# A change to a kernel

A Trainium2 kernel in raw Bass. Each change is traced through the code before it is run; then its result is given, and at the end why.

## The inputs

The reference program's inputs, by name, type and shape:

~~~text
x: float32 [10000, 768]
src: int32 [20000]
dst: int32 [20000]
L0_gnn_W0: float32 [768, 768]
L0_gnn_al0: float32 [12, 64]
L0_gnn_ar0: float32 [12, 64]
L0_gnn_b0: float32 [768]
L0_gnn_W1: float32 [768, 768]
L0_gnn_al1: float32 [12, 64]
L0_gnn_ar1: float32 [12, 64]
L0_gnn_b1: float32 [768]
L0_gnn_W2: float32 [768, 768]
L0_gnn_al2: float32 [1, 768]
L0_gnn_ar2: float32 [1, 768]
L0_gnn_b2: float32 [768]
L1_gnn_W1: float32 [1024, 768]
L1_gnn_att_src1: float32 [8, 128]
L1_gnn_att_dst1: float32 [8, 128]
L1_gnn_b1: float32 [1024]
L1_gnn_W2: float32 [768, 1024]
L1_gnn_att_src2: float32 [1, 768]
L1_gnn_att_dst2: float32 [1, 768]
L1_gnn_b2: float32 [768]
~~~

## The kernel

This version passes the check below. Parts that the changes do not touch are left out, as marked.

~~~python
from contextlib import ExitStack
import concourse.bass as bass
from concourse import mybir
ALU = mybir.AluOpType
ACT = mybir.ActivationFunctionType
F32 = mybir.dt.float32
I32 = mybir.dt.int32
AX = mybir.AxisListType.X
P = 128
NODES = 10000
TILES = (NODES + P - 1) // P
ROWS = TILES * P
EDGES = 20000
EC = (EDGES + P - 1) // P
EPAD = EC * P
D = 768
DW = 1024
SLOPE = 0.2
LN_EPS = 1e-5
FAR = 1 << 20
NONE = -2e30
FLOOR = -1e30
BUCKETS = 8
RING = 4
START, LEN, SELF, NODE, SRC = 0, 1, 2, 3, 4
ROW = 8
STEPS, FURTHER = TILES, 2 * TILES + 1
ZMAX = 1044
class Layer:
    def __init__(self, din, heads, dim, eps, residual):
        self.din, self.heads, self.dim = din, heads, dim
        self.out = heads * dim
        self.kc = din // P
        self.groups = 2 if self.out == D else 3
        self.width = -(-(self.out + 2 * heads) // (2 * self.groups)) * 2 * self.groups
        self.cols = self.width // self.groups
        self.eps, self.residual = eps, residual
LAYERS = [Layer(D, 12, 64, 1e-30, True), Layer(D, 12, 64, 1e-30, True), Layer(D, 1, 768, 1e-30, True),
          Layer(D, 8, 128, 1e-16, False), Layer(DW, 1, 768, 1e-16, False)]
AFTER = ["elu", "elu", "norm_x", "relu", "norm_y"]
class Tile:
    def __init__(self, t, par, use):
        self.t, self.par, self.use = t, par, use
    def ahead(self):
        return Tile(self.t + 1, 1 - self.par, self.use + self.par)
    def back(self, n):
        if (self.par + n) % 2 == self.par:
            return Tile(self.t - n, self.par, self.use - n // 2)
        if self.par == 1:
            return Tile(self.t - n, 0, self.use - (n - 1) // 2)
        return Tile(self.t - n, 1, self.use - (n + 1) // 2)
def tile_loop(eng, body, peel, tail=0):
    for t in range(peel):
        body(Tile(t, t % 2, t // 2))
    pairs = (TILES - peel - tail) // 2
    with eng.Fori(0, pairs) as i:
        for k in range(2):
            par = (peel + k) % 2
            body(Tile(i * 2 + (peel + k), par, i + (peel + k) // 2))
    for t in range(peel + 2 * pairs, TILES):
        body(Tile(t, t % 2, t // 2))
LAST = Tile(TILES - 1, (TILES - 1) % 2, (TILES - 1) // 2)
USES = [(TILES + 1) // 2, TILES // 2]
def gat_program(nc, x_tiles, x_rows, dst_ext, src_ext, edge_no, node_rows, ident_in, before_in,
                weights, lefts, rights, biases, out):
    with ExitStack() as ctx:
        def sb(name, shape, dt=F32):
            return ctx.enter_context(nc.sbuf_tensor(name, shape, dt))
        def sem(name):
            return ctx.enter_context(nc.semaphore(name))
        z_dram = [nc.dram_tensor(f"z{a}_rows", (ROWS, L.width), F32).ap() for a, L in enumerate(LAYERS)]
        y_dram = nc.dram_tensor("y_rows", (ROWS, D), F32).ap()
        node_tab = nc.dram_tensor("node_tab", (ROWS, ROW), I32).ap()
        place_tab = nc.dram_tensor("place_tab", (ROWS, ROW), I32).ap()
# ... lines 75 to 77 left out
        acc = sb("acc", [P, DW])
        prod = sb("prod", [P, 2, DW])
# ... lines 80 to 83 left out
        bias = sb("bias", [P, DW])
        resid = sb("resid", [P, 2, D])
        normed = sb("normed", [P, 2, D])
        ident = sb("ident", [P, P])
        before = sb("before", [P, P])
# ... lines 89 to 101 left out
        idx_tab = sb("idx_tab", [P, TILES, 4], I32)
        mask_tab = sb("mask_tab", [P, TILES, 2])
        len_tab = sb("len_tab", [P, TILES, 2])
        sched = sb("sched", [P, 3 * TILES + 3], I32)
        slots = sb("slots", [P, 4])
        gidx = sb("gidx", [P, 2, 4], I32)
        sidx = sb("sidx", [P, 2, 1], I32)
        yidx = sb("yidx", [P, 2, 1], I32)
# ... lines 110 to 122 left out
        w_s = sb("w_s", [P, 2, 12])
# ... lines 124 to 128 left out
        xslot = sb("xslot", [P, 2])
        xmask = sb("xmask", [P, 2])
        stats = sb("stats", [P, 2, 6])
        mean_var = sb("mean_var", [P, 2])
        rstd = sb("rstd", [P, 2])
        leftright = [own_nb[:, 0], own_nb[:, 1], extra, h, resid]
        onehot = normed[:, 0, 0:BUCKETS * TILES]
        running = normed[:, 1, 0:BUCKETS * TILES]
        zeros = acc[:, 0:EC]
        across = acc[:, 2 * P:7 * P]
        most = scans[:, 0:2, :].rearrange("p q c -> p (q c)")
# ... lines 140 to 145 left out
        zps = ctx.enter_context(nc.psum_tensor("zps", [P, 2, 3, 512], F32))
        tps = ctx.enter_context(nc.psum_tensor("tps", [P, 1024], F32))
# ... lines 148 to 151 left out
        x_in = [sem(f"x_in{i}") for i in range(2)]
        z0_out = [sem(f"z0_out{i}") for i in range(2)]
        bias_in = sem("bias_in")
        schain = sem("schain")
        wchain = sem("wchain")
        chain = sem("chain")
        xchain = sem("xchain")
# ... lines 159 to 162 left out
        achain = sem("achain")
# ... lines 164 to 190 left out
        acc_ready = sem("acc_ready")
        elu_ready = sem("elu_ready")
        rstd_ready = sem("rstd_ready")
        h_ready = sem("h_ready")
        normed_ready = sem("normed_ready")
# ... lines 196 to 202 left out
        def alone(eng):
            eng.sem_inc(waits_met, 1)
        def heads_of(ap, L):
            return ap.rearrange("p (h d) -> p h d", h=L.heads)
        def over_dim(ap, L):
            return ap.unsqueeze(2).to_broadcast([P, L.heads, L.dim])
        @block.sync
        def _(sp):
# ... lines 211 to 217 left out
            def load_weights(a):
                L = LAYERS[a]
                sp.dma_start(w_sb[a][:, :, 0:L.out], weights[a].rearrange("(c p) n -> p c n", p=P)).then_inc(w_in[a], 16)
                sp.dma_start(leftright[a][:, 0, 0:L.out], lefts[a].to_broadcast([P, L.out])).then_inc(w_in[a], 16)
                sp.dma_start(leftright[a][:, 1, 0:L.out], rights[a].to_broadcast([P, L.out])).then_inc(w_in[a], 16)
            def load_bias(a):
                L = LAYERS[a]
                sp.dma_start(bias[:, 0:L.out], biases[a].to_broadcast([P, L.out])).then_inc(bias_in, 16)
# ... lines 226 to 229 left out
            def store_z0(T):
                sp.wait_ge(z_ready, T.t + 1)
                sp.dma_start(z_dram[0].rearrange("(t p) n -> t p n", p=P)[bass.ds(T.t, 1)].rearrange("t p n -> (t p) n"),
                             zout[:, T.par, 0:LAYERS[0].width]).then_inc(z0_out[T.par], 16)
            def move(T):
                if not (isinstance(T.t, int) and T.t < 2):
                    sp.wait_ge(mm_done, T.t - 1)
                sp.dma_start(hT[:, T.par, 0:D], x_tiles[bass.ds(T.t, 1)].rearrange("t p n -> (t p) n")).then_inc(x_in[T.par], 16)
                if not (isinstance(T.t, int) and T.t < 2):
                    store_z0(T.back(2))
# ... lines 240 to 246 left out
        def _(pe):
            def products(a, T):
                L = LAYERS[a]
                for g in range(L.groups):
                    for c in range(L.kc):
                        mm = pe.matmul(zps[:, T.par, g, 0:L.cols], hT[:, T.par, c * P:(c + 1) * P],
                                       w_sb[a][:, c, g * L.cols:(g + 1) * L.cols],
                                       start=(c == 0), stop=(c == L.kc - 1))
                mm.then_inc(mm_done, 1)
            def first_layer(T):
                pe.wait_ge(x_in[T.par], (T.use + 1) * 16)
                if not (isinstance(T.t, int) and T.t < 2):
                    pe.wait_ge(z_ready, T.t - 1)
                products(0, T)
# ... lines 261 to 288 left out
            for a in range(1, 5):
                L = LAYERS[a]
                base = (a - 1) * TILES
                def turn_h(T):
                    pe.wait_ge(h_ready, T.t + base + 1)
                    if not (isinstance(T.t, int) and T.t + base == 0):
                        pe.wait_ge(hT_ready, T.t + base)
                    for c in range(L.kc):
                        src = normed if AFTER[a - 1] == "norm_x" else h
                        turn = pe.transpose(tps[:, c * P:(c + 1) * P], src[:, T.par, c * P:(c + 1) * P], ident[:])
                    turn.then_inc(turned, 1)
                def multiply(T):
                    pe.wait_ge(hT_ready, T.t + base + 1)
                    pe.wait_ge(z_ready, T.t + a * TILES - 1)
                    products(a, T)
                def step(T):
                    turn_h(T)
                    if not isinstance(T.t, int):
                        multiply(T.back(1))
# ... lines 308 to 310 left out
        def _(act):
            def take_z(a, T):
                L = LAYERS[a]
                act.wait_ge(mm_done, T.t + a * TILES + 1)
                act.activation(zout[:, T.par, 0:L.width].rearrange("p (g n) -> p g n", g=L.groups),
                               zps[:, T.par, 0:L.groups, 0:L.cols], ACT.Copy).then_inc(z_ready, 1)
            def first_layer(T):
                if not (isinstance(T.t, int) and T.t < 2):
                    act.wait_ge(z0_out[T.par], T.use * 16)
                take_z(0, T)
            tile_loop(act, first_layer, 3)
            act.wait_ge(tables_ready, 1)
            for a in range(5):
                L = LAYERS[a]
                base = a * TILES
                total = act.value_load(sched[0:1, STEPS + TILES:STEPS + TILES + 1], min_val=0, max_val=EDGES)
                step_base = total * a
                def weigh(T):
                    act.wait_ge(dif_ready, T.t + base + 1)
                    act.activation(p_s[:, T.par, :, 0:L.heads], dif[:, T.par, :, 0:L.heads], ACT.Exp).then_inc(exp_ready, 1)
                def weigh_extra(T):
                    n = act.value_load(sched[0:1, bass.ds(T.t, 1)], min_val=0, max_val=EDGES)
                    done = act.value_load(sched[0:1, bass.ds(T.t + STEPS, 1)], min_val=0, max_val=EDGES)
                    with act.If(n > 0):
                        with act.Fori(0, n) as j:
                            act.wait_ge(xdif_ready, step_base + done + j + 1)
                            act.activation(xp_s[:, :, 0:L.heads], xdif[:, :, 0:L.heads], ACT.Exp).then_inc(xexp_ready, 1)
                def finish(T):
                    if AFTER[a] == "elu":
                        elus = (a * TILES + T.t)
                        act.wait_ge(acc_ready, elus + 1)
                        act.activation(relus[:, 0:D], acc[:, 0:D], ACT.Relu, scale=-1.0).then_inc(achain, 1)
                        act.wait_ge(achain, elus + 1)
                        act.activation(expo[:, 0:D], relus[:, 0:D], ACT.Exp, scale=-1.0).then_inc(elu_ready, 1)
                    if AFTER[a].startswith("norm"):
                        norms = (TILES * (1 if a == 4 else 0)) + T.t
                        act.wait_ge(acc_ready, 2 * TILES + norms + 1)
                        act.activation(rstd[:, 0:1], mean_var[:, 1:2], ACT.Ln).then_inc(achain, 1)
                        act.wait_ge(achain, 2 * TILES + norms + 1)
                        act.activation(rstd[:, 1:2], rstd[:, 0:1], ACT.Exp, scale=-0.5).then_inc(rstd_ready, 1)
                def take_h(T):
                    M = LAYERS[a + 1]
                    act.wait_ge(turned, T.t + base + 1)
                    act.wait_ge(mm_done, T.t + (a + 1) * TILES - 1)
                    if AFTER[a] == "relu":
                        act.activation(hT[:, T.par, 0:M.din], tps[:, 0:M.din], ACT.Relu).then_inc(hT_ready, 1)
                    else:
                        act.activation(hT[:, T.par, 0:M.din], tps[:, 0:M.din], ACT.Copy,
                                       bias=-1.0 if AFTER[a] == "elu" else 0.0).then_inc(hT_ready, 1)
                def free_and_take_z(T, first_two):
                    if not first_two:
                        act.wait_ge(z_out[T.par], (USES[T.par] * a + T.use) * 16)
                    take_z(a + 1, T)
                def step(T):
                    weigh_extra(T)
                    finish(T)
                    if not (isinstance(T.t, int) and T.t == TILES - 1):
                        weigh(T.ahead())
                    if a < 4:
                        take_h(T)
                        if not (isinstance(T.t, int) and T.t < 2):
                            free_and_take_z(T.back(2), isinstance(T.t, int) and T.t < 4)
                weigh(Tile(0, 0, 0))
                tile_loop(act, step, 4, 1)
                if a < 4:
                    free_and_take_z(LAST.back(1), False)
                    free_and_take_z(LAST, False)
        @block.gpsimd
        def _(pool):
            def scatter(ncols, before_cols, table):
                def column(c, j):
                    pool.wait_ge(staged, c + before_cols + 1)
                    alone(pool)
                    pool.indirect_dma_start(
                        out=table, out_offset=bass.IndirectOffsetOnAxis(ap=stage[:, j, ROW:ROW + 1], axis=0),
                        in_=stage[:, j, 0:ROW], in_offset=None, bounds_check=ROWS - 1, oob_is_err=False,
                    ).then_inc(ring_out[j], 16)
# ... lines 388 to 402 left out
            def rows_of(table, target, index, signal):
                pool.indirect_dma_start(
                    out=target, out_offset=None, in_=table,
                    in_offset=bass.IndirectOffsetOnAxis(ap=index, axis=0),
                    bounds_check=ROWS - 1, oob_is_err=False).then_inc(signal, 16)
            def to_rows(table, source, index, signal):
                pool.indirect_dma_start(
                    out=table, out_offset=bass.IndirectOffsetOnAxis(ap=index, axis=0),
                    in_=source, in_offset=None, bounds_check=ROWS - 1, oob_is_err=False).then_inc(signal, 16)
            for a in range(5):
                L = LAYERS[a]
# ... lines 414 to 420 left out
                        pool.wait_ge(z_out[i], 16 * USES[i] * a)
                    if a == 4:
                        pool.wait_ge(y_out[i], 16 * USES[i])
                total = pool.value_load(sched[0:1, STEPS + TILES:STEPS + TILES + 1], min_val=0, max_val=EDGES)
                further = pool.value_load(sched[0:1, FURTHER + TILES:FURTHER + TILES + 1], min_val=0, max_val=EDGES)
                step_base, further_base = total * a, further * a
                def fetch(T):
                    if isinstance(T.t, int) and T.t < 2:
                        if a:
                            pool.wait_ge(rows_used, base)
                    else:
                        pool.wait_ge(rows_used, T.t + base - 1)
                        alone(pool)
                    pool.tensor_copy(gidx[:, T.par, :], idx_tab[:, bass.ds(T.t, 1), :].rearrange("p t k -> p (t k)")).then_inc(gcopied, 1)
                    pool.tensor_copy(glen[:], len_tab[:, bass.ds(T.t, 1), :].rearrange("p t k -> p (t k)")).then_inc(gcopied, 1)
                    pool.tensor_copy(gslot[:], slots[:, 2:4]).then_inc(gcopied, 1)
                    pool.wait_ge(gcopied, (T.t + base + 1) * 3)
                    alone(pool)
                    for k in range(2):
                        rows_of(z_dram[a], own_nb[:, T.par, k, 0:L.width], gidx[:, T.par, k:k + 1], gathered[T.par])
                    if norm:
                        rows_of(x_rows if a == 2 else y_dram, resid[:, T.par, :], gidx[:, T.par, 0:1], gathered[T.par])
                def fetch_extra(T):
                    n = pool.value_load(sched[0:1, bass.ds(T.t, 1)], min_val=0, max_val=EDGES)
                    done = pool.value_load(sched[0:1, bass.ds(T.t + STEPS, 1)], min_val=0, max_val=EDGES)
                    done_further = pool.value_load(sched[0:1, bass.ds(T.t + FURTHER, 1)], min_val=0, max_val=EDGES)
                    with pool.If(n > 0):
                        pool.wait_ge(extra_used, step_base + done + 1)
                        alone(pool)
                        for k in range(2):
                            rows_of(z_dram[a], extra[:, k, 0:L.width], gidx[:, T.par, 2 + k:3 + k], extra_in)
                    with pool.If(n > 1):
                        with pool.Fori(1, n) as j:
                            g = further_base + done_further + j - 1
                            pool.tensor_scalar(gfar[:], gslot[:], glen[:, 0:1], float(FAR), ALU.is_ge, ALU.mult).then_inc(gchain, 1)
                            pool.tensor_scalar(gedge_f[:], gslot[:], glen[:, 1:2], None, ALU.add).then_inc(gchain, 1)
                            pool.memset(gsrc[:], FAR).then_inc(gchain, 1)
                            pool.wait_ge(gchain, g * 6 + 3)
                            alone(pool)
                            pool.tensor_tensor(gedge_f[:], gedge_f[:], gfar[:], ALU.add).then_inc(gchain, 1)
                            pool.tensor_scalar(gslot[:], gslot[:], 2.0, None, ALU.add).then_inc(gchain, 1)
                            pool.wait_ge(gchain, g * 6 + 5)
                            alone(pool)
                            pool.tensor_copy(gedge[:], gedge_f[:]).then_inc(gchain, 1)
                            pool.wait_ge(gchain, g * 6 + 6)
                            alone(pool)
                            for k in range(2):
                                pool.indirect_dma_start(
                                    out=gsrc[:, k:k + 1], out_offset=None, in_=src_ext.rearrange("(n o) -> n o", o=1),
                                    in_offset=bass.IndirectOffsetOnAxis(ap=gedge[:, k:k + 1], axis=0),
                                    bounds_check=EDGES - 1, oob_is_err=False).then_inc(src_in, 16)
                            pool.wait_ge(src_in, g * 32 + 32)
                            alone(pool)
                            pool.wait_ge(extra_used, step_base + done + j + 1)
                            alone(pool)
                            for k in range(2):
                                rows_of(z_dram[a], extra[:, k, 0:L.width], gsrc[:, k:k + 1], extra_in)
                            pool.wait_ge(extra_in, (step_base + done + j) * 32 + 32)
                            alone(pool)
                def spread_z(T):
                    pool.wait_ge(z_ready, T.t + base + TILES + 1)
                    alone(pool)
                    pool.tensor_copy(sidx[:, T.par, :], idx_tab[:, bass.ds(T.t, 1), 0:1].rearrange("p t k -> p (t k)")).then_inc(scopied, 1)
                    pool.wait_ge(scopied, T.t + base + 1)
                    alone(pool)
                    to_rows(z_dram[a + 1], zout[:, T.par, 0:LAYERS[a + 1].width], sidx[:, T.par, :], z_out[T.par])
                def spread_y(T):
                    pool.wait_ge(normed_ready, T.t + norms + 1)
                    alone(pool)
                    pool.tensor_copy(yidx[:, T.par, :], idx_tab[:, bass.ds(T.t, 1), 0:1].rearrange("p t k -> p (t k)")).then_inc(ycopied, 1)
                    pool.wait_ge(ycopied, T.t + norms + 1)
                    alone(pool)
                    to_rows(y_dram if a == 2 else out, normed[:, T.par, :], yidx[:, T.par, :], y_out[T.par])
                def step(T):
                    fetch(T)
                    fetch_extra(T)
                    if norm and not (isinstance(T.t, int) and T.t < 1):
                        spread_y(T.back(1))
                    if a < 4 and not (isinstance(T.t, int) and T.t < 3):
                        spread_z(T.back(3))
                tile_loop(pool, step, 3)
                if norm:
                    spread_y(LAST)
                if a < 4:
                    for n in (2, 1, 0):
                        spread_z(LAST.back(n))
            for i in range(2):
                pool.wait_ge(y_out[i], 16 * 2 * USES[i])
        @block.vector
        def _(dve):
            chained = [0]
            def link(ins):
                ins.then_inc(chain, 1)
                chained[0] += 1
                dve.wait_ge(chain, chained[0])
# ... lines 516 to 518 left out
            link(dve.memset(carried[:], 0.0))
            for k in range(4):
                link(dve.memset(slots[:, k:k + 1], float(k + 1)))
            for a, L in enumerate(LAYERS):
                used = L.out + 2 * L.heads
                if used < L.width:
                    link(dve.memset(w_sb[a][:, :, used:L.width], 0.0))
# ... lines 526 to 561 left out
            def wlink(ins, at):
                ins.then_inc(wchain, 1)
                dve.wait_ge(wchain, at)
            def score_columns(a):
                L = LAYERS[a]
# ... lines 567 to 578 left out
                def column(c, j, turn):
                    if not (isinstance(turn, int) and turn == 0):
                        dve.wait_ge(ring_out[j], turn * 16)
                    dve.tensor_copy(stage[:, j, :], source[:, bass.ds(c, 1), :].rearrange("p t k -> p (t k)")).then_inc(staged, 1)
# ... lines 583 to 631 left out
            dve.wait_ge(lens_turned, 1)
            dve.tensor_reduce(most[0:TILES, 0:1], tps[0:TILES, 0:P], AX, ALU.max).then_inc(most_ready, 1)
            dve.wait_ge(most_turned, 1)
            link(dve.memset(sched[:], 0))
            link(dve.memset(most[0:1, :], 0.0))
            link(dve.tensor_copy(sched[0:1, 0:TILES], tps[0:1, 512:512 + TILES]))
            link(dve.tensor_scalar(sched[0:1, 0:TILES], sched[0:1, 0:TILES], 1, None, ALU.logical_shift_right))
            link(dve.tensor_copy(most[0:1, 0:TILES], sched[0:1, 0:TILES]))
            link(dve.tensor_tensor_scan(most[0:1, STEPS + 1:STEPS + 1 + TILES], one_row[0:1, 0:TILES], most[0:1, 0:TILES],
                                        0.0, ALU.mult, ALU.add))
# ... lines 642 to 649 left out
            for a in range(5):
                L = LAYERS[a]
                H = L.heads
                norm = AFTER[a].startswith("norm")
                base = a * TILES
                rows_a = 3 if norm else 2
                total = dve.value_load(sched[0:1, STEPS + TILES:STEPS + TILES + 1], min_val=0, max_val=EDGES)
                step_base = total * a
                per_tile = [0]
                dve.wait_ge(bias_in, 16 * (a + 1))
                def weighted(target, rows, weight, add):
                    if H == 1:
                        if add:
                            return [lambda: dve.scalar_tensor_tensor(target, rows, weight, target, ALU.mult, ALU.add)]
                        return [lambda: dve.tensor_scalar(target, rows, weight, None, ALU.mult)]
                    if not add:
                        return [lambda: dve.tensor_tensor(heads_of(target, L), heads_of(rows, L), over_dim(weight, L), ALU.mult)]
                    return [lambda: dve.tensor_tensor(heads_of(prod[:, 0, 0:L.out], L), heads_of(rows, L), over_dim(weight, L), ALU.mult),
                            lambda: dve.tensor_tensor(target, target, prod[:, 0, 0:L.out], ALU.add)]
                def pair(ap):
                    return ap.unsqueeze(1).to_broadcast([P, 2, H])
                total_ = acc[:, 0:L.out]
                def own_er(T):
                    return own_nb[:, T.par, 0, L.out + H:L.out + 2 * H]
                def linker(signal, start, here):
                    def link(ins):
                        ins.then_inc(signal, 1)
                        here[0] += 1
                        dve.wait_ge(signal, start + here[0])
                    return link
                def scores(T):
                    here = [0]
                    link = linker(schain, (T.t + base) * 4, here)
                    dve.wait_ge(gathered[T.par], (T.use * rows_a + (rows_before[T.par] + rows_a)) * 16)
                    rows = own_nb[:, T.par]
                    e = e_s[:, :, 0:H]
                    link(dve.tensor_tensor(e, rows[:, :, L.out:L.out + H], pair(own_er(T)), ALU.add))
                    link(dve.scalar_tensor_tensor(e, e, SLOPE, e, ALU.mult, ALU.max))
                    link(dve.tensor_tensor(e, e, mask_tab[:, bass.ds(T.t, 1), :].rearrange("p t k -> p (t k)").unsqueeze(2).to_broadcast([P, 2, H]), ALU.add))
                    link(dve.scalar_tensor_tensor(m_s[:, T.par, 0:H], e_s[:, 0, 0:H], FLOOR, e_s[:, 1, 0:H], ALU.max, ALU.max))
                    assert here[0] == 4
                    dve.tensor_tensor(dif[:, T.par, :, 0:H], e, pair(m_s[:, T.par, 0:H]), ALU.subtract).then_inc(dif_ready, 1)
                def sums(T, link):
                    rows = own_nb[:, T.par]
                    link(dve.tensor_copy(xslot[:], slots[:, 0:2]))
                    dve.wait_ge(exp_ready, T.t + base + 1)
                    p2 = p_s[:, T.par, :, 0:H]
                    link(dve.scalar_tensor_tensor(den[:, 0, 0:H], p2[:, 0, :], L.eps, p2[:, 1, :], ALU.add, ALU.add))
                    link(dve.reciprocal(rden[:, 0:H], den[:, 0, 0:H]))
                    link(dve.tensor_tensor(w_s[:, :, 0:H], p2, pair(rden[:, 0:H]), ALU.mult))
                    if L.residual:
                        link(dve.tensor_scalar(w_s[:, 0, 0:H], w_s[:, 0, 0:H], 1.0, None, ALU.add))
                    if H == 1:
                        link(dve.scalar_tensor_tensor(total_, rows[:, 0, 0:L.out], w_s[:, 0, 0:1], bias[:, 0:L.out], ALU.mult, ALU.add))
                        link(dve.scalar_tensor_tensor(total_, rows[:, 1, 0:L.out], w_s[:, 1, 0:1], total_, ALU.mult, ALU.add))
                    else:
                        link(dve.tensor_tensor(prod[:, :, 0:L.out].rearrange("p k (h d) -> p k h d", h=H),
                                               rows[:, :, 0:L.out].rearrange("p k (h d) -> p k h d", h=H),
                                               w_s[:, :, 0:H].unsqueeze(3).to_broadcast([P, 2, H, L.dim]), ALU.mult))
                        link(dve.tensor_tensor(total_, prod[:, 0, 0:L.out], prod[:, 1, 0:L.out], ALU.add))
                    n = dve.value_load(sched[0:1, bass.ds(T.t, 1)], min_val=0, max_val=EDGES)
                    done = dve.value_load(sched[0:1, bass.ds(T.t + STEPS, 1)], min_val=0, max_val=EDGES)
                    with dve.If(n > 0):
                        with dve.Fori(0, n) as j:
                            extra_step(T, done, j)
                X_LINKS = [23, 23, 21, 20, 20]
                def extra_step(T, done, j):
                    here = [0]
                    link = linker(xchain, total * sum(X_LINKS[:a]) + (done + j) * X_LINKS[a], here)
                    dve.wait_ge(extra_in, (step_base + done + j) * 32 + 32)
                    e = xe_s[:, :, 0:H]
                    m0, m1 = m_s[:, T.par, 0:H], xm_s[:, 0:H]
                    link(dve.tensor_scalar(xmask[:], xslot[:], len_tab[:, bass.ds(T.t, 1), 0:1].rearrange("p t k -> p (t k)"), NONE, ALU.is_ge, ALU.mult))
                    link(dve.tensor_scalar(xslot[:], xslot[:], 2.0, None, ALU.add))
                    link(dve.tensor_tensor(e, extra[:, :, L.out:L.out + H], pair(own_er(T)), ALU.add))
                    link(dve.scalar_tensor_tensor(e, e, SLOPE, e, ALU.mult, ALU.max))
                    link(dve.tensor_tensor(e, e, xmask[:].unsqueeze(2).to_broadcast([P, 2, H]), ALU.add))
                    link(dve.tensor_tensor(m1, xe_s[:, 0, 0:H], m0, ALU.max))
                    link(dve.tensor_tensor(m1, xe_s[:, 1, 0:H], m1, ALU.max))
                    link(dve.tensor_tensor(xdif[:, 0:2, 0:H], e, pair(m1), ALU.subtract))
                    dve.tensor_tensor(xdif[:, 2, 0:H], m0, m1, ALU.subtract).then_inc(xdif_ready, 1)
                    dve.wait_ge(xexp_ready, step_base + done + j + 1)
                    link(dve.tensor_copy(m0, m1))
                    link(dve.tensor_tensor(den[:, 1, 0:H], den[:, 0, 0:H], xp_s[:, 2, 0:H], ALU.mult))
                    link(dve.tensor_tensor(rden[:, 0:H], xp_s[:, 0, 0:H], xp_s[:, 1, 0:H], ALU.add))
                    link(dve.tensor_tensor(den[:, 0, 0:H], den[:, 1, 0:H], rden[:, 0:H], ALU.add))
                    link(dve.reciprocal(rden[:, 0:H], den[:, 0, 0:H]))
                    link(dve.tensor_tensor(xw_s[:, 2, 0:H], den[:, 1, 0:H], rden[:, 0:H], ALU.mult))
                    link(dve.tensor_tensor(xw_s[:, 0:2, 0:H], xp_s[:, 0:2, 0:H], pair(rden[:, 0:H]), ALU.mult))
                    for make in weighted(total_, total_, xw_s[:, 2, 0:H], False):
                        link(make())
                    for k in range(2):
                        for make in weighted(total_, extra[:, k, 0:L.out], xw_s[:, k, 0:H], True):
                            link(make())
                    if L.residual or H == 1:
                        link(dve.tensor_scalar(xw_s[:, 3, 0:H], xw_s[:, 2, 0:H], -1.0, 1.0, ALU.mult, ALU.add))
                    if L.residual:
                        for make in weighted(total_, own_nb[:, T.par, 0, 0:L.out], xw_s[:, 3, 0:H], True):
                            link(make())
                    if H == 1:
                        for make in weighted(total_, bias[:, 0:L.out], xw_s[:, 3, 0:H], True):
                            link(make())
                    dve.sem_inc(extra_used, 1)
                    assert here[0] == X_LINKS[a], (a, here)
                def settle(T, link):
                    v = total_
                    if norm:
                        link(dve.tensor_tensor(v, v, resid[:, T.par, :], ALU.add))
                    if AFTER[a] == "relu":
                        dve.wait_ge(turned, T.t + base - 1)
                        dve.tensor_tensor(h[:, T.par, 0:L.out], v, bias[:, 0:L.out], ALU.add).then_inc(h_ready, 1)
                        dve.wait_ge(h_ready, T.t + base + 1)
                    elif H > 1:
                        link(dve.tensor_tensor(v, v, bias[:, 0:L.out], ALU.add))
                    if norm:
                        for g in range(2):
                            link(dve.bn_stats(stats[:, g, :], v[:, g * (D // 2):(g + 1) * (D // 2)]))
                        alone(dve)
                        link(dve.bn_aggr(mean_var[:], stats[:].rearrange("p g s -> p (g s)")))
                        dve.tensor_scalar(mean_var[:, 1:2], mean_var[:, 1:2], LN_EPS, None, ALU.add).then_inc(acc_ready, 1)
                    if AFTER[a] == "elu":
                        dve.sem_inc(acc_ready, 1)
                    dve.sem_inc(rows_used, 1)
                def finish(T):
                    v = total_
                    norms = T.t + TILES * (1 if a == 4 else 0)
                    if AFTER[a] == "elu":
                        dve.wait_ge(elu_ready, T.t + base + 1)
                        if a > 0 or not (isinstance(T.t, int) and T.t < 2):
                            dve.wait_ge(turned, T.t + base - 1)
                        dve.scalar_tensor_tensor(h[:, T.par, 0:D], v, 0.0, expo[:, 0:D], ALU.max, ALU.add).then_inc(h_ready, 1)
                        dve.wait_ge(h_ready, T.t + base + 1)
                    if norm:
                        dve.wait_ge(rstd_ready, norms + 1)
                        if a == 2:
                            dve.wait_ge(turned, T.t + base - 1)
                            if not (isinstance(T.t, int) and T.t < 2):
                                dve.wait_ge(y_out[T.par], T.use * 16)
                        else:
                            dve.wait_ge(y_out[T.par], (T.use + USES[T.par]) * 16)
                        dve.tensor_scalar(normed[:, T.par, :], v, mean_var[:, 0:1], rstd[:, 1:2], ALU.subtract, ALU.mult).then_inc(normed_ready, 1)
                        dve.wait_ge(normed_ready, norms + 1)
                        if a == 2:
                            dve.sem_inc(h_ready, 1)
                def tile(T):
                    here = [0]
                    link = linker(chain, T.t * per_tile[0] + links_before, here)
                    sums(T, link)
                    settle(T, link)
                    if not (isinstance(T.t, int) and T.t == TILES - 1):
                        scores(T.ahead())
                    finish(T)
                    per_tile[0] = here[0]
                scores(Tile(0, 0, 0))
                tile_loop(dve, tile, 2, 1)
                links_before += TILES * per_tile[0]
                for i in range(2):
                    rows_before[i] += rows_a * USES[i]
def ring_uses(cols, j):
    return cols // RING + (1 if j < cols % RING else 0)
_WEIGHTS = ["L0_gnn_W0", "L0_gnn_W1", "L0_gnn_W2", "L1_gnn_W1", "L1_gnn_W2"]
_LEFTS = ["L0_gnn_al0", "L0_gnn_al1", "L0_gnn_al2", "L1_gnn_att_src1", "L1_gnn_att_src2"]
_RIGHTS = ["L0_gnn_ar0", "L0_gnn_ar1", "L0_gnn_ar2", "L1_gnn_att_dst1", "L1_gnn_att_dst2"]
_BIASES = ["L0_gnn_b0", "L0_gnn_b1", "L0_gnn_b2", "L1_gnn_b1", "L1_gnn_b2"]
def kernel(**inputs):
# ... lines 815 to 819 left out
    def give(name, a):
        a = np.ascontiguousarray(a)
        arrays["in_" + name] = a
        aps[name] = nc.dram_tensor("in_" + name, a.shape, mybir.dt.from_np(a.dtype), kind="ExternalInput").ap()
# ... lines 824 to 842 left out
    out = nc.dram_tensor("out_rows", (ROWS, D), F32, kind="ExternalOutput").ap()
# ... lines 844 to 849 left out
~~~

## The check

Each version is built for the chip and then run in the instruction-level simulator with its race detector on. The run must end, and the outputs must be finite and agree with the reference within bounds. A version can fail by a data race, a semaphore race, a deadlock, NaN or inf, wrong values, a read of memory that it has not written, or a refusal by the build. The simulator fills memory that was never written with NaN and refuses most reads of bytes that still belong to an earlier tile.

## Change 1, to the kernel above

~~~diff
--- before.py
+++ after.py
@@ -20,11 +20,13 @@
 FAR = 1 << 20
 NONE = -2e30
 FLOOR = -1e30
+RSQRT_BITS = 0x5F3759DF
 BUCKETS = 8
 RING = 4
 START, LEN, SELF, NODE, SRC = 0, 1, 2, 3, 4
 ROW = 8
 STEPS, FURTHER = TILES, 2 * TILES + 1
+STEPPED, FURTHERED, LINKED = 3 * TILES + 2, 3 * TILES + 3, 3 * TILES + 4
 ZMAX = 1044
 class Layer:
     def __init__(self, din, heads, dim, eps, residual):
@@ -44,6 +46,8 @@
     def ahead(self):
         return Tile(self.t + 1, 1 - self.par, self.use + self.par)
     def back(self, n):
+        if n == 0:
+            return self
         if (self.par + n) % 2 == self.par:
             return Tile(self.t - n, self.par, self.use - n // 2)
         if self.par == 1:
@@ -102,8 +106,8 @@
         idx_tab = sb("idx_tab", [P, TILES, 4], I32)
         mask_tab = sb("mask_tab", [P, TILES, 2])
         len_tab = sb("len_tab", [P, TILES, 2])
-        sched = sb("sched", [P, 3 * TILES + 3], I32)
-        slots = sb("slots", [P, 4])
+        sched = sb("sched", [P, 3 * TILES + 5], I32)
+        slots = sb("slots", [P, 5])
         gidx = sb("gidx", [P, 2, 4], I32)
         sidx = sb("sidx", [P, 2, 1], I32)
         yidx = sb("yidx", [P, 2, 1], I32)
@@ -129,8 +133,8 @@
         xslot = sb("xslot", [P, 2])
         xmask = sb("xmask", [P, 2])
         stats = sb("stats", [P, 2, 6])
-        mean_var = sb("mean_var", [P, 2])
-        rstd = sb("rstd", [P, 2])
+        mean_var = sb("mean_var", [P, 2, 2])
+        rstd = sb("rstd", [P, 2, 4], I32)
         leftright = [own_nb[:, 0], own_nb[:, 1], extra, h, resid]
         onehot = normed[:, 0, 0:BUCKETS * TILES]
         running = normed[:, 1, 0:BUCKETS * TILES]
@@ -152,6 +156,7 @@
         x_in = [sem(f"x_in{i}") for i in range(2)]
         z0_out = [sem(f"z0_out{i}") for i in range(2)]
         bias_in = sem("bias_in")
+        nchain = sem("nchain")
         schain = sem("schain")
         wchain = sem("wchain")
         chain = sem("chain")
@@ -322,16 +327,18 @@
             act.wait_ge(tables_ready, 1)
             for a in range(5):
                 L = LAYERS[a]
+                norm = AFTER[a].startswith("norm")
                 base = a * TILES
+                stepped = act.value_load(sched[0:1, STEPPED:STEPPED + 1], min_val=0, max_val=TILES)
                 total = act.value_load(sched[0:1, STEPS + TILES:STEPS + TILES + 1], min_val=0, max_val=EDGES)
                 step_base = total * a
                 def weigh(T):
                     act.wait_ge(dif_ready, T.t + base + 1)
                     act.activation(p_s[:, T.par, :, 0:L.heads], dif[:, T.par, :, 0:L.heads], ACT.Exp).then_inc(exp_ready, 1)
                 def weigh_extra(T):
-                    n = act.value_load(sched[0:1, bass.ds(T.t, 1)], min_val=0, max_val=EDGES)
-                    done = act.value_load(sched[0:1, bass.ds(T.t + STEPS, 1)], min_val=0, max_val=EDGES)
-                    with act.If(n > 0):
+                    with act.If(stepped > T.t):
+                        n = act.value_load(sched[0:1, bass.ds(T.t, 1)], min_val=1, max_val=EDGES)
+                        done = act.value_load(sched[0:1, bass.ds(T.t + STEPS, 1)], min_val=0, max_val=EDGES)
                         with act.Fori(0, n) as j:
                             act.wait_ge(xdif_ready, step_base + done + j + 1)
                             act.activation(xp_s[:, :, 0:L.heads], xdif[:, :, 0:L.heads], ACT.Exp).then_inc(xexp_ready, 1)
@@ -345,9 +352,20 @@
                     if AFTER[a].startswith("norm"):
                         norms = (TILES * (1 if a == 4 else 0)) + T.t
                         act.wait_ge(acc_ready, 2 * TILES + norms + 1)
-                        act.activation(rstd[:, 0:1], mean_var[:, 1:2], ACT.Ln).then_inc(achain, 1)
-                        act.wait_ge(achain, 2 * TILES + norms + 1)
-                        act.activation(rstd[:, 1:2], rstd[:, 0:1], ACT.Exp, scale=-0.5).then_inc(rstd_ready, 1)
+                        v = mean_var[:, T.par, 1:2]
+                        y, y2, vy2, c = (rstd[:, T.par, k:k + 1].bitcast(F32) for k in range(4))
+                        at = norms * 11 + 2 * TILES
+                        for k in range(3):
+                            steps = [lambda: act.activation(y2, y, ACT.Square),
+                                     lambda: act.activation(vy2, y2, ACT.Copy, scale=v),
+                                     lambda: act.activation(c, vy2, ACT.Identity, scale=-0.5, bias=slots[:, 4:5]),
+                                     lambda: act.activation(y, c, ACT.Copy, scale=y)]
+                            for m, make in enumerate(steps):
+                                if k == 2 and m == 3:
+                                    make().then_inc(rstd_ready, 1)
+                                else:
+                                    make().then_inc(achain, 1)
+                                    act.wait_ge(achain, at + (4 * k + m + 1))
                 def take_h(T):
                     M = LAYERS[a + 1]
                     act.wait_ge(turned, T.t + base + 1)
@@ -361,18 +379,26 @@
                     if not first_two:
                         act.wait_ge(z_out[T.par], (USES[T.par] * a + T.use) * 16)
                     take_z(a + 1, T)
+                late = 1 if norm else 0
                 def step(T):
                     weigh_extra(T)
-                    finish(T)
+                    if not norm:
+                        finish(T)
                     if not (isinstance(T.t, int) and T.t == TILES - 1):
                         weigh(T.ahead())
+                    if norm:
+                        finish(T)
                     if a < 4:
-                        take_h(T)
-                        if not (isinstance(T.t, int) and T.t < 2):
-                            free_and_take_z(T.back(2), isinstance(T.t, int) and T.t < 4)
+                        if not (isinstance(T.t, int) and T.t < late):
+                            take_h(T.back(late))
+                        if not (isinstance(T.t, int) and T.t < 2 + late):
+                            free_and_take_z(T.back(2 + late), isinstance(T.t, int) and T.t < 4 + late)
                 weigh(Tile(0, 0, 0))
-                tile_loop(act, step, 4, 1)
+                tile_loop(act, step, 5, 1)
                 if a < 4:
+                    if late:
+                        take_h(LAST)
+                        free_and_take_z(LAST.back(2), False)
                     free_and_take_z(LAST.back(1), False)
                     free_and_take_z(LAST, False)
         @block.gpsimd
@@ -421,6 +447,8 @@
                         pool.wait_ge(z_out[i], 16 * USES[i] * a)
                     if a == 4:
                         pool.wait_ge(y_out[i], 16 * USES[i])
+                stepped = pool.value_load(sched[0:1, STEPPED:STEPPED + 1], min_val=0, max_val=TILES)
+                furthered = pool.value_load(sched[0:1, FURTHERED:FURTHERED + 1], min_val=0, max_val=TILES)
                 total = pool.value_load(sched[0:1, STEPS + TILES:STEPS + TILES + 1], min_val=0, max_val=EDGES)
                 further = pool.value_load(sched[0:1, FURTHER + TILES:FURTHER + TILES + 1], min_val=0, max_val=EDGES)
                 step_base, further_base = total * a, further * a
@@ -441,15 +469,16 @@
                     if norm:
                         rows_of(x_rows if a == 2 else y_dram, resid[:, T.par, :], gidx[:, T.par, 0:1], gathered[T.par])
                 def fetch_extra(T):
-                    n = pool.value_load(sched[0:1, bass.ds(T.t, 1)], min_val=0, max_val=EDGES)
-                    done = pool.value_load(sched[0:1, bass.ds(T.t + STEPS, 1)], min_val=0, max_val=EDGES)
-                    done_further = pool.value_load(sched[0:1, bass.ds(T.t + FURTHER, 1)], min_val=0, max_val=EDGES)
-                    with pool.If(n > 0):
+                    with pool.If(stepped > T.t):
+                        done = pool.value_load(sched[0:1, bass.ds(T.t + STEPS, 1)], min_val=0, max_val=EDGES)
                         pool.wait_ge(extra_used, step_base + done + 1)
                         alone(pool)
                         for k in range(2):
                             rows_of(z_dram[a], extra[:, k, 0:L.width], gidx[:, T.par, 2 + k:3 + k], extra_in)
-                    with pool.If(n > 1):
+                    with pool.If(furthered > T.t):
+                        n = pool.value_load(sched[0:1, bass.ds(T.t, 1)], min_val=2, max_val=EDGES)
+                        done = pool.value_load(sched[0:1, bass.ds(T.t + STEPS, 1)], min_val=0, max_val=EDGES)
+                        done_further = pool.value_load(sched[0:1, bass.ds(T.t + FURTHER, 1)], min_val=0, max_val=EDGES)
                         with pool.Fori(1, n) as j:
                             g = further_base + done_further + j - 1
                             pool.tensor_scalar(gfar[:], gslot[:], glen[:, 0:1], float(FAR), ALU.is_ge, ALU.mult).then_inc(gchain, 1)
@@ -491,18 +520,20 @@
                     pool.wait_ge(ycopied, T.t + norms + 1)
                     alone(pool)
                     to_rows(y_dram if a == 2 else out, normed[:, T.par, :], yidx[:, T.par, :], y_out[T.par])
+                lag = 5 if norm else 4
                 def step(T):
                     fetch(T)
                     fetch_extra(T)
-                    if norm and not (isinstance(T.t, int) and T.t < 1):
-                        spread_y(T.back(1))
-                    if a < 4 and not (isinstance(T.t, int) and T.t < 3):
-                        spread_z(T.back(3))
-                tile_loop(pool, step, 3)
+                    if norm and not (isinstance(T.t, int) and T.t < 3):
+                        spread_y(T.back(3))
+                    if a < 4 and not (isinstance(T.t, int) and T.t < lag):
+                        spread_z(T.back(lag))
+                tile_loop(pool, step, 5)
                 if norm:
-                    spread_y(LAST)
+                    for n in (2, 1, 0):
+                        spread_y(LAST.back(n))
                 if a < 4:
-                    for n in (2, 1, 0):
+                    for n in range(lag - 1, -1, -1):
                         spread_z(LAST.back(n))
             for i in range(2):
                 pool.wait_ge(y_out[i], 16 * 2 * USES[i])
@@ -519,6 +550,7 @@
             link(dve.memset(carried[:], 0.0))
             for k in range(4):
                 link(dve.memset(slots[:, k:k + 1], float(k + 1)))
+            link(dve.memset(slots[:, 4:5], 1.5))
             for a, L in enumerate(LAYERS):
                 used = L.out + 2 * L.heads
                 if used < L.width:
@@ -635,6 +667,10 @@
             link(dve.memset(sched[:], 0))
             link(dve.memset(most[0:1, :], 0.0))
             link(dve.tensor_copy(sched[0:1, 0:TILES], tps[0:1, 512:512 + TILES]))
+            for least, place in ((1, LINKED), (2, STEPPED), (4, FURTHERED)):
+                link(dve.tensor_scalar(most[0:1, 0:TILES], tps[0:1, 512:512 + TILES], float(least), None, ALU.is_ge))
+                link(dve.tensor_reduce(most[0:1, place:place + 1], most[0:1, 0:TILES], AX, ALU.add))
+                link(dve.tensor_copy(sched[0:1, place:place + 1], most[0:1, place:place + 1]))
             link(dve.tensor_scalar(sched[0:1, 0:TILES], sched[0:1, 0:TILES], 1, None, ALU.logical_shift_right))
             link(dve.tensor_copy(most[0:1, 0:TILES], sched[0:1, 0:TILES]))
             link(dve.tensor_tensor_scan(most[0:1, STEPS + 1:STEPS + 1 + TILES], one_row[0:1, 0:TILES], most[0:1, 0:TILES],
@@ -653,6 +689,8 @@
                 norm = AFTER[a].startswith("norm")
                 base = a * TILES
                 rows_a = 3 if norm else 2
+                stepped = dve.value_load(sched[0:1, STEPPED:STEPPED + 1], min_val=0, max_val=TILES)
+                linked = dve.value_load(sched[0:1, LINKED:LINKED + 1], min_val=0, max_val=TILES)
                 total = dve.value_load(sched[0:1, STEPS + TILES:STEPS + TILES + 1], min_val=0, max_val=EDGES)
                 step_base = total * a
                 per_tile = [0]
@@ -668,7 +706,8 @@
                             lambda: dve.tensor_tensor(target, target, prod[:, 0, 0:L.out], ALU.add)]
                 def pair(ap):
                     return ap.unsqueeze(1).to_broadcast([P, 2, H])
-                total_ = acc[:, 0:L.out]
+                def total_of(T):
+                    return prod[:, T.par, 0:D] if norm else acc[:, 0:L.out]
                 def own_er(T):
                     return own_nb[:, T.par, 0, L.out + H:L.out + 2 * H]
                 def linker(signal, start, here):
@@ -690,6 +729,7 @@
                     assert here[0] == 4
                     dve.tensor_tensor(dif[:, T.par, :, 0:H], e, pair(m_s[:, T.par, 0:H]), ALU.subtract).then_inc(dif_ready, 1)
                 def sums(T, link):
+                    total_ = total_of(T)
                     rows = own_nb[:, T.par]
                     link(dve.tensor_copy(xslot[:], slots[:, 0:2]))
                     dve.wait_ge(exp_ready, T.t + base + 1)
@@ -701,20 +741,27 @@
                         link(dve.tensor_scalar(w_s[:, 0, 0:H], w_s[:, 0, 0:H], 1.0, None, ALU.add))
                     if H == 1:
                         link(dve.scalar_tensor_tensor(total_, rows[:, 0, 0:L.out], w_s[:, 0, 0:1], bias[:, 0:L.out], ALU.mult, ALU.add))
-                        link(dve.scalar_tensor_tensor(total_, rows[:, 1, 0:L.out], w_s[:, 1, 0:1], total_, ALU.mult, ALU.add))
+                        alone(dve)
+                        with dve.If(linked > T.t):
+                            dve.scalar_tensor_tensor(total_, rows[:, 1, 0:L.out], w_s[:, 1, 0:1], total_, ALU.mult, ALU.add).then_inc(nchain, 1)
+                        with dve.Else():
+                            dve.sem_inc(nchain, 1)
+                        dve.wait_ge(nchain, T.t + (TILES if a == 4 else 0) + 1)
                     else:
                         link(dve.tensor_tensor(prod[:, :, 0:L.out].rearrange("p k (h d) -> p k h d", h=H),
                                                rows[:, :, 0:L.out].rearrange("p k (h d) -> p k h d", h=H),
                                                w_s[:, :, 0:H].unsqueeze(3).to_broadcast([P, 2, H, L.dim]), ALU.mult))
                         link(dve.tensor_tensor(total_, prod[:, 0, 0:L.out], prod[:, 1, 0:L.out], ALU.add))
-                    n = dve.value_load(sched[0:1, bass.ds(T.t, 1)], min_val=0, max_val=EDGES)
-                    done = dve.value_load(sched[0:1, bass.ds(T.t + STEPS, 1)], min_val=0, max_val=EDGES)
-                    with dve.If(n > 0):
+                    alone(dve)
+                    with dve.If(stepped > T.t):
+                        n = dve.value_load(sched[0:1, bass.ds(T.t, 1)], min_val=1, max_val=EDGES)
+                        done = dve.value_load(sched[0:1, bass.ds(T.t + STEPS, 1)], min_val=0, max_val=EDGES)
                         with dve.Fori(0, n) as j:
                             extra_step(T, done, j)
                 X_LINKS = [23, 23, 21, 20, 20]
                 def extra_step(T, done, j):
                     here = [0]
+                    total_ = total_of(T)
                     link = linker(xchain, total * sum(X_LINKS[:a]) + (done + j) * X_LINKS[a], here)
                     dve.wait_ge(extra_in, (step_base + done + j) * 32 + 32)
                     e = xe_s[:, :, 0:H]
@@ -752,7 +799,7 @@
                     dve.sem_inc(extra_used, 1)
                     assert here[0] == X_LINKS[a], (a, here)
                 def settle(T, link):
-                    v = total_
+                    v = total_of(T)
                     if norm:
                         link(dve.tensor_tensor(v, v, resid[:, T.par, :], ALU.add))
                     if AFTER[a] == "relu":
@@ -765,13 +812,16 @@
                         for g in range(2):
                             link(dve.bn_stats(stats[:, g, :], v[:, g * (D // 2):(g + 1) * (D // 2)]))
                         alone(dve)
-                        link(dve.bn_aggr(mean_var[:], stats[:].rearrange("p g s -> p (g s)")))
-                        dve.tensor_scalar(mean_var[:, 1:2], mean_var[:, 1:2], LN_EPS, None, ALU.add).then_inc(acc_ready, 1)
+                        mv, guess = mean_var[:, T.par, :], rstd[:, T.par, 0:1]
+                        link(dve.bn_aggr(mv, stats[:].rearrange("p g s -> p (g s)")))
+                        link(dve.tensor_scalar(mv[:, 1:2], mv[:, 1:2], LN_EPS, None, ALU.add))
+                        link(dve.tensor_scalar(guess, mv[:, 1:2].bitcast(I32), 1, None, ALU.logical_shift_right))
+                        dve.tensor_scalar(guess, guess, -1.0, float(RSQRT_BITS), ALU.mult, ALU.add).then_inc(acc_ready, 1)
                     if AFTER[a] == "elu":
                         dve.sem_inc(acc_ready, 1)
                     dve.sem_inc(rows_used, 1)
                 def finish(T):
-                    v = total_
+                    v = total_of(T)
                     norms = T.t + TILES * (1 if a == 4 else 0)
                     if AFTER[a] == "elu":
                         dve.wait_ge(elu_ready, T.t + base + 1)
@@ -787,7 +837,7 @@
                                 dve.wait_ge(y_out[T.par], T.use * 16)
                         else:
                             dve.wait_ge(y_out[T.par], (T.use + USES[T.par]) * 16)
-                        dve.tensor_scalar(normed[:, T.par, :], v, mean_var[:, 0:1], rstd[:, 1:2], ALU.subtract, ALU.mult).then_inc(normed_ready, 1)
+                        dve.tensor_scalar(normed[:, T.par, :], v, mean_var[:, T.par, 0:1], rstd[:, T.par, 0:1].bitcast(F32), ALU.subtract, ALU.mult).then_inc(normed_ready, 1)
                         dve.wait_ge(normed_ready, norms + 1)
                         if a == 2:
                             dve.sem_inc(h_ready, 1)
@@ -798,10 +848,15 @@
                     settle(T, link)
                     if not (isinstance(T.t, int) and T.t == TILES - 1):
                         scores(T.ahead())
-                    finish(T)
+                    if not norm:
+                        finish(T)
+                    elif not (isinstance(T.t, int) and T.t == 0):
+                        finish(T.back(1))
                     per_tile[0] = here[0]
                 scores(Tile(0, 0, 0))
-                tile_loop(dve, tile, 2, 1)
+                tile_loop(dve, tile, 4, 1)
+                if norm:
+                    finish(LAST)
                 links_before += TILES * per_tile[0]
                 for i in range(2):
                     rows_before[i] += rows_a * USES[i]
~~~

### Trace

1. Hunks in order.
- Constants: `RSQRT_BITS`; `STEPPED, FURTHERED, LINKED` = 239, 240, 241 with TILES = 79.
- `Tile.back(0)` returns self.
- `sched` grows to 242 columns and `slots` to 5; `mean_var` becomes [P,2,2]; `rstd` becomes [P,2,4] I32; new semaphore `nchain`.
- ScalarE: `weigh_extra` is guarded by `stepped > T.t`; the Ln/Exp pair becomes three four-instruction Newton rounds on `achain`; in norm layers `finish(T)` follows `weigh(T+1)`, `take_h` lags by 1 and `take_z` by 3; peel is 5.
- GpSimd: `fetch_extra` guards; `spread_y` lags 3; `spread_z` lags 4 or 5; peel 5.
- VectorE: `slots[:, 4:5]`; three counts into `most` and `sched`; `total_of` uses `prod[:, T.par]` in norm layers; If/Else on `linked`; a bit-level first guess; `finish(T.back(1))` one tile late; peel 4.

2. Index arithmetic. T=1 (par 1, use 0): `back(1)` gives Tile(0,0,0). T=5 (par 1, use 2): `back(5)` gives Tile(0,0,0). T=6 (par 0, use 3): `back(5)` gives Tile(1,1,0). T=4 (par 0, use 2): `back(3)` gives Tile(1,1,0). ScalarE peel 5, tail 1: 36 pairs cover 5..76, then 77 and 78 are literal, so the test for TILES-1 sees an int. VectorE peel 4, tail 1: 37 pairs cover 4..77, then 78. GpSimd: 37 pairs cover 5..78. In norm layers `T.t < 4 + late` makes T=3,4 take tiles 0,1 without a wait; both are peeled. All agree.

3. Counts in `sched`. Cumulative steps occupy columns 80..158, cumulative further steps should end at FURTHER+TILES = 238; 239..241 lie beyond and within 242. `most[0:1, 0:TILES]` is clobbered by each comparison, but `link(dve.tensor_copy(most[0:1, 0:TILES], sched[0:1, 0:TILES]))` restores it before the scan. Each write is linked. Thresholds: n = len >> 1, so n>0 means len≥2 and n>1 means len≥4; a second row matters for len≥1. They match 2, 4, 1.

4. Does `stepped > T.t` equal `n > 0` for tile T? Only if tile maxima descend, at least across these thresholds. The sort with `BUCKETS = 8` is in left-out lines. Eight buckets can separate lengths 1, 2 and 4, and the names `onehot` and `running` fit a counting sort. Its direction is not printed, so this is a remaining uncertainty, as is the length of `scans`, which must exceed 241 flattened columns.

5. Skipping the second row. With `linked` false every lane's len is 0, so row 1 is masked by `mask_tab`, its exponential is 0, and the removed term adds 0. VectorE waits `nchain` at T+1, or TILES+T+1 in layer 4. Either branch increments once, and each increment is waited for before the next can be issued. The first product is linked before the branch. `dve.Else()` on an engine is a form not otherwise printed; nothing printed contradicts it.

6. `achain`. The elu layers add 2·79 = 158. A norm tile has 12 instructions, the last of which signals `rstd_ready`, leaving 11. `at = norms * 11 + 2 * TILES`: the first tile waits for 159..169, the second starts at 169, and layer 4 starts at 158+869. Round 1's fourth instruction waits at+4 before round 2 squares y. The deepest wait is k=2, m=2, at+11. Consistent.

7. Newton values. y2=y², vy2=v·y², c=1.5−0.5·vy2, y=c·y: correct. The guess shifts raw bits as I32, then computes RSQRT_BITS−g through fp32. The Trainium skill's VectorE page says integers are exact only below 2^24, so is the guess ruined? Values near 2^30 round by at most tens of units in the bit pattern, about 1e-5 relative; the guess is a few percent off anyway, and three rounds give about 2e-3, 5e-6, then fp32 level. Closed. The ScalarE page allows `[128,1]` pointer operands for scale and bias, so `scale=v`, `scale=y` and `bias=slots[:, 4:5]` are legal; 1.5 is written before `tables_ready`.

8. First-write and reuse of `rstd` and `mean_var`. `bn_aggr`, the epsilon add and the shift are linked; the last guess signals `acc_ready`, on which ScalarE waits for 2·TILES+norms+1. Tile T overwrites the parity of T−2: VectorE `finish(T-2)` ran in tile T−1 after `rstd_ready`, and waited `normed_ready`. Ordered.

9. Does `prod[:, T.par, 0:D]` collide with scratch use? In `weighted` scratch is used only when H>1; norm layers 2 and 4 have H=1. Overwriting in tile T follows `finish(T-2)` with its `normed_ready` wait. The layer 2 to 3 change follows `finish(LAST)`. Closed.

10. `resid` and `own_nb`: `finish` reads neither; `rows_used` follows the linked reads in `settle`. The late finish leaves them free.

11. Deadlock trace, layer 2, middle T=20. ScalarE step 20: `weigh_extra(20)`, `weigh(21)` needs VectorE `scores(21)`, issued before its `finish(19)`; then `finish(20)` needs `settle(20)`, earlier still. VectorE `finish(19)` needs `rstd_ready` of 19, from ScalarE step 19. ScalarE `take_h(19)` then needs TensorE's transpose of 19, which needs that finish and `hT_ready` for 18, taken in ScalarE step 19. No cycle.
`take_z(17)` needs tile 17's product: TensorE's step 18 multiplies 17 after `z_ready` for 15, taken in step 18. It also needs `z_out` of 15, sent by GpSimd step 20 (20−5).

12. Can GpSimd step 20 reach that? `fetch(20)` needs `settle(18)`. If tile 20 has further steps, its loop needs VectorE `extra_step(20)` and ScalarE `weigh_extra(20)`, first in ScalarE's step. `spread_y(17)` needs `finish(17)` from VectorE tile 18. `spread_z(15)` needs `z_ready` of 15 from ScalarE step 18. Reached. VectorE `finish(19)` waits `y_out` of 17, sent in the same GpSimd step, whose needs are `settle(18)` and tile 20's extra steps; those come in tile 20's `sums`, before `finish(19)`. No cycle.

13. Non-norm layers: ScalarE step T takes T−2 and waits `z_out` of T−4, sent in GpSimd step T; that needs `take_z(T-4)` from ScalarE step T−2. Closed.

14. Ends of layer 2. ScalarE step 78 takes h 77 and z 75, then `take_h(LAST)` and z 76, 77, 78. GpSimd step 78 sends y 75 and z 73; the tail sends y 76, 77, 78 then z 74..78. VectorE `finish(LAST)` waits `y_out` of 76, first in the tail, and transpose of 76. z 76 waits for z 74 sent, after `spread_y(LAST)`, which needs `finish(LAST)`; that needs ScalarE's `finish(78)`, already passed. Completes.

15. Chain link counts: `finish` has no links, and the If/Else is outside `link`, so `per_tile[0]` is constant per layer. `yidx[T.par]` reuse is still ordered by `y_out` through `normed_ready`. SBUF growth is small; the total cannot be formed.

16. No fault follows from the printed lines. The riskiest access is the later-finished `prod[:, T.par]` with its per-parity `rstd`; it is closed by `dve.wait_ge(normed_ready, norms + 1)` in `finish(T.back(1))`. Residual risk lies in the hidden sort order and in builder acceptance of `dve.Else()`. The forecast is a pass.

Verdict before the run: it passes the check (chance of passing: 77 in 100).

### Result

The version passed the check.

## Why change 1 passed

A near version deadlocked:

~~~text
DeadlockException: Deadlock detected!
simulate(): machine quiescent with 6 timeline(s) still parked — deadlock:
  Core 0: DVE waits for an instruction of its own.
  The program has branches, so an instruction said to be still to come may never run.
  Core 0: DVE is stuck at I-13027 (EventSemaphore, just before kernel.py:757): nchain (Sem113) is 1 and must be >= 159. DVE I-13206 (TensorScalarPtr, kernel.py:746) would add 1, but comes 82 instructions after this wait, on the same engine; 25 more instructions would add to it.
[cut]
~~~

From that version to this one:

~~~diff
--- before.py
+++ after.py
@@ -747,5 +747,5 @@
                         with dve.Else():
                             dve.sem_inc(nchain, 1)
-                        dve.wait_ge(nchain, T.t + base + 1)
+                        dve.wait_ge(nchain, T.t + (TILES if a == 4 else 0) + 1)
                     else:
                         link(dve.tensor_tensor(prod[:, :, 0:L.out].rearrange("p k (h d) -> p k h d", h=H),
~~~

The change is easiest to break at `nchain`, a new counter with a hand-computed target.

It rises only in the `if H == 1:` path. By `LAYERS` that means layers 2 and 4, and each of the 79 tiles adds one through either the `If` or the `Else` branch. So the count before layer 4 is 79, not four layers' worth. The line that respects this is `dve.wait_ge(nchain, T.t + (TILES if a == 4 else 0) + 1)`: 1 for layer 2's first tile, 80 for layer 4's.

The near version waited for `T.t + base + 1`. With `base = a * TILES`, layer 2 gives 158, so tile 0 waits for 159. The message reports exactly that: nchain "is 1 and must be >= 159". The next increment, I-13206, comes 82 instructions after the wait on the same engine, so VectorE blocks itself. Layer 4 would have asked for 317 where 80 is reached (not run).

The rule comes from the code and the message: a wait's target may count only increments issued before it, or by another engine that can still run.

The delayed norm work holds separately: `finish(T.back(1))` waits on `rstd_ready` for a tile ScalarE has already been able to finish, and `prod`, `mean_var` and `rstd` are held per parity.

On a chip. No chip run of this version is shown, and a pass in the simulator leaves that open.

The trace in hindsight. The forecast was right. Step 5 decided the place the near version exposes: it gives the targets T+1 and TILES+T+1 and one increment per tile in either branch. Steps 11 to 14 close the pipeline waits, and their tile numbers recount correctly. Step 4 left the sort order open because its lines are not printed, and the size of `scans` likewise. The passing run settles both for the checked input, along with the builder's acceptance of `dve.Else()` raised in step 5. It does not show that the sort holds for every graph.

To carry over. When a change adds a semaphore counted only in some layers, recompute each wait target from the increments issued so far in those layers; do not reuse a base that also counts earlier layers in which it does not rise.
